# A change to a kernel

A Trainium2 kernel in raw Bass. Each change is traced through the code before it is run; then its result is given, and at the end why.

## The kernel

This version passes the check below.

~~~python
import concourse.bass as bass
from concourse import mybir
from contextlib import ExitStack
FP32 = mybir.dt.float32
FP32R = mybir.dt.float32r
I32 = mybir.dt.int32
ALU = mybir.AluOpType
ACT = mybir.ActivationFunctionType
AX = mybir.AxisListType
def afm_tower(nc, gnn, ids, tables, w1, b1, w2, b2, w3, attn_w, attn_b, out):
    P = 128
    B, D = gnn.shape
    F = len(tables)
    T = B // P
    K = (F - 1) // 2
    FX = F + K
    PAIRS = K * F
    HALF = PAIRS // 2
    GROUPS = 4
    STEPS = P // GROUPS
    ALL = T * STEPS
    COLS = GROUPS * PAIRS
    CHUNKS = 5
    SLOTS = CHUNKS
    WIDE, THIN = 424, 416
    EDGES = ([0, 424, 848, 1272, 1696, 2112], [0, 416, 840, 1264, 1688, 2112])
    assert EDGES[0][-1] == EDGES[1][-1] == COLS and ALL % 2 == 0
    H1, H2 = w1.shape[1], w2.shape[1]
    M1, M2 = H1 // P, H2 // P
    FU = 8
    XJ = -(-F // FU)
    I = F - 1
    QS = P // I
    FJ = 4
    FN = STEPS // FJ
    NATIVE_2 = (2, 5, 8, 11, 14, 17)
    NATIVE = [2 if S % STEPS in NATIVE_2 else 1 for S in range(ALL)]
    NATIVE[0], NATIVE[1] = 4, 3
    SPLIT = COLS - THIN
    INNER_BUFS, HI_BUFS, LO_BUFS, FM_BUFS = 3, 3, 2, 3
    RING = 3
    FIELDS_AT = (7, 10, 13, 16)
    XT_AT = (18, 20, 22, 24, 26)
    MLP_AT = (19, 21, 23)
    MAX_AT, EXP_AT, INV_AT, SCALE_AT, TURN_AT = 1, 2, 2, 3, 4
    PART_END = [STEPS * (t + 1) for t in range(T - 1)] + [ALL - FN, ALL]
    def part_at(S, after):
        return PART_END.index(S - after) if S - after in PART_END else None
    LAST_FIELDS_AT = (ALL - 3, ALL - 2)
    def jobs_of(S):
        t, s = divmod(S, STEPS)
        jobs = []
        if s in FIELDS_AT and t > 0:
            jobs.append(("fields", t - 1, FIELDS_AT.index(s)))
        if s in XT_AT and t + 1 < T:
            jobs.append(("x_t", t + 1, XT_AT.index(s)))
        if s in MLP_AT and t > 0:
            jobs.append(("mlp", t - 1, MLP_AT.index(s)))
        if S in LAST_FIELDS_AT:
            jobs.append(("fields", T - 1, LAST_FIELDS_AT.index(S)))
        return jobs
    units = [("x_t", 0, c) for c in range(XJ)]
    for S in range(ALL):
        pair, odd = divmod(S, 2)
        units += [("hidden", pair, j) for j in ((3, 4) if odd else (0, 1, 2))] + jobs_of(S)
    units += [("fields", T - 1, c) for c in (2, 3)] + [("mlp", T - 1, n) for n in range(3)]
    place = {u: n for n, u in enumerate(units)}
    ctx = ExitStack()
    with ctx:
        def sb(name, shape, dt=FP32):
            return ctx.enter_context(nc.sbuf_tensor(name, shape, dt))
        def pb(name, shape):
            return ctx.enter_context(nc.psum_tensor(name, shape, FP32))
        def sem(name):
            return ctx.enter_context(nc.semaphore(name))
        ids_all = sb("ids_all", [P, T, F], I32)
        x_rows = sb("x_rows", [P, F, D])
        xt = sb("xt", [D, 2, P, FX])
        inner = sb("inner", [D, INNER_BUFS, COLS])
        inner_hi = sb("inner_hi", [D, HI_BUFS, SPLIT], FP32R)
        inner_lo = sb("inner_lo", [D, LO_BUFS, SPLIT], FP32R)
        fm = sb("fm", [P, FM_BUFS, COLS])
        GB = 34 * (STEPS // 2 - 1) + 34
        gnn_blocks = sb("gnn_blocks", [P, GROUPS, GB])
        x_fields = sb("x_fields", [P, 2, FN, D])
        exp_pairs = sb("exp_pairs", [P, F * FX])
        attn = sb("attn", [P, I, I])
        attn_turned = sb("attn_turned", [P, STEPS, I])
        attn_t = sb("attn_t", [P, 2, QS, FN, I])
        w1_sb = sb("w1_sb", [P, 2, H1])
        w2_sb = sb("w2_sb", [P, M1, H2])
        w3_sb = sb("w3_sb", [P, M2])
        b1_sb = sb("b1_sb", [P, M1])
        b2_sb = sb("b2_sb", [P, M2])
        attn_wt = sb("attn_wt", [D, P])
        attn_wt_hi = sb("attn_wt_hi", [D, P], FP32R)
        attn_wt_lo = sb("attn_wt_lo", [D, P], FP32R)
        attn_b_sb = sb("attn_b_sb", [P, 1])
        gnn_t = sb("gnn_t", [P, B])
        pooled = sb("pooled", [D, P])
        h1 = sb("h1", [P, M1, P])
        h2 = sb("h2", [P, M2, P])
        y_row = sb("y_row", [1, P])
        ident = sb("ident", [P, P])
        neg_max = sb("neg_max", [P, 1])
        exp_sum = sb("exp_sum", [P, 1])
        inv_sum = sb("inv_sum", [P, 1])
        gnn_rows = x_fields[:, 0, 0:T, :]
        attn_w_rows = x_fields[:, 1, 0, :]
        weighted = attn[:].rearrange("p a b -> p (a b)").rearrange("p (b f) -> p b f", f=I)
        weighted_tail = inner[:, 0, 0:QS * FN * I].rearrange("p (b f) -> p b f", f=I)
        ring = [pb(f"ring{i}", [P, 2, 512]) for i in range(RING)]
        scores = pb("scores", [P, 2, 512])
        scores_v = scores[:, :, 0:HALF]
        x_dram = nc.dram_tensor("x_dram", (B, F, D), FP32, kind="Internal").ap()
        s_ids = sem("ids_loaded")
        s_gather = [sem(f"rows_gathered{c}") for c in range(XJ)]
        s_store = sem("rows_stored")
        s_fields = [sem(f"fields_loaded{i}") for i in range(2)]
        s_small = sem("small_inputs_loaded")
        s_weights = sem("mlp_weights_loaded")
        s_const = sem("constants_made")
        s_zero = sem("zeros_made")
        s_setup_t = sem("setup_transposed")
        s_setup = sem("setup_copied")
        s_blocks = sem("gnn_blocks_written")
        s_inner = sem("inner_ready")
        s_hi = sem("inner_hi_ready")
        s_lo = sem("inner_lo_ready")
        s_hidden = sem("hidden_ready")
        s_fm = sem("fm_ready")
        s_red = sem("two_steps_reduced")
        s_max = sem("max_ready")
        s_exp = sem("exp_ready")
        s_inv = sem("softmax_chain")
        s_repeat = sem("fields_repeated")
        s_attn = sem("attn_scaled")
        s_spread = [sem(f"attn_t_written{i}") for i in range(2)]
        s_tail_high = sem("tail_attn_high_rows_turned")
        s_tail_attn = sem("tail_attn_t_written")
        s_fields_done = sem("fields_filled")
        s_half = sem("half_of_last_fields_filled")
        s_mlp_done = sem("mlp_filled")
        s_xt_done = sem("x_t_filled")
        s_mlp_out = sem("mlp_evacuated")
        s_xt_out = sem("x_t_evacuated")
        s_weighted = sem("weighted_ready")
        s_pooled = sem("pooled_summed")
        s_half_weighted = sem("half_of_last_weighted_ready")
        s_half_pooled = sem("half_of_last_pooled_summed")
        s_pooled100 = sem("pooled_scaled")
        s_out = sem("out_stored")
        def slot(unit):
            return ring[place[unit] % RING]
        def taken_out(unit):
            kind, a, b = unit
            if kind == "hidden":
                return s_fm, SLOTS * a + b + 1
            if kind == "fields":
                return s_weighted, FJ * a + b + 1
            if kind == "mlp":
                return s_mlp_out, 3 * a + b + 1
            return s_xt_out, XJ * a + b + 1
        def fields_in(c):
            return min(FU, F - FU * c)
        def native_cols(S):
            return EDGES[S % 2][NATIVE[S]]
        def chunk_place(S, c):
            pair, odd = divmod(S, 2)
            j, h = divmod(CHUNKS * odd + c, 2)
            return slot(("hidden", pair, j)), h
        block = ctx.enter_context(nc.Block())
        @block.sync
        def _(sp):
            def load_fields(t, c, dst, signal):
                for q in range(QS):
                    first = t * P + QS * FN * c + q
                    rows = x_dram[first:first + QS * (FN - 1) + 1:QS, 1:F, :]
                    sp.dma_start(dst[q * I:(q + 1) * I], rows.rearrange("n f d -> f n d")).then_inc(signal, 16)
            def spread_attn(c):
                for q in range(QS):
                    own = slice(q * I, (q + 1) * I)
                    sp.dma_start(attn_t[own, c % 2, q], attn_turned[own, c * FN:(c + 1) * FN, :])\
                        .then_inc(s_spread[c % 2], 16)
            def store_rows(t):
                for c in range(XJ):
                    sp.wait_ge(s_gather[c], 16 * fields_in(c) * (t + 1))
                sp.dma_start(x_dram[t * P:(t + 1) * P, :, :], x_rows[:]).then_inc(s_store, 16)
            sp.dma_start(ids_all[:], ids.rearrange("(t p) f -> p t f", p=P)).then_inc(s_ids, 16)
            sp.dma_start(attn_w_rows, attn_w).then_inc(s_small, 16)
            sp.dma_start(gnn_rows, gnn.rearrange("(t p) a -> p t a", p=P)).then_inc(s_small, 16)
            sp.dma_start(attn_b_sb[:], attn_b.rearrange("(a n) -> a n", n=1), allow_slow_non_contiguous=True).then_inc(s_small, 16)
            sp.dma_start(w1_sb[:], w1[0:2 * P, :].rearrange("(k p) n -> p k n", p=P)).then_inc(s_weights, 16)
            sp.dma_start(h1[:].rearrange("p m b -> p (m b)"), w1[2 * P:3 * P, :]).then_inc(s_weights, 16)
            sp.dma_start(w2_sb[:], w2.rearrange("(k p) n -> p k n", p=P)).then_inc(s_weights, 16)
            sp.dma_start(w3_sb[:], w3.rearrange("(k p) n -> p (k n)", p=P), allow_slow_non_contiguous=True).then_inc(s_weights, 16)
            sp.dma_start(b1_sb[:], b1.rearrange("(m p) -> p m", p=P), allow_slow_non_contiguous=True).then_inc(s_weights, 16)
            sp.dma_start(b2_sb[:], b2.rearrange("(m p) -> p m", p=P), allow_slow_non_contiguous=True).then_inc(s_weights, 16)
            store_rows(0)
            store_rows(1)
            sp.wait_ge(s_setup_t, 2)
            sp.wait_ge(s_store, 16)
            load_fields(0, 0, x_fields[:, 0], s_fields[0])
            load_fields(0, 1, x_fields[:, 1], s_fields[1])
            for t in range(T - 1):
                sp.wait_ge(s_inv, 3 * (t + 1))
                spread_attn(0)
                spread_attn(1)
                for c in (2, 3):
                    sp.wait_ge(s_fields_done, FJ * t + c - 1)
                    load_fields(t, c, x_fields[:, c % 2], s_fields[c % 2])
                    spread_attn(c)
                if t + 2 < T:
                    store_rows(t + 2)
                sp.wait_ge(s_store, 16 * (t + 2))
                for c in (0, 1):
                    sp.wait_ge(s_fields_done, FJ * t + c + 3)
                    load_fields(t + 1, c, x_fields[:, c], s_fields[c])
            sp.wait_ge(s_inv, 3 * T)
            spread_attn(0)
            spread_attn(1)
            sp.wait_ge(s_fields_done, FJ * (T - 1) + 1)
            load_fields(T - 1, 2, x_fields[:, 0], s_fields[0])
            spread_attn(2)
            sp.wait_ge(s_fields_done, FJ * (T - 1) + 2)
            load_fields(T - 1, 3, x_fields[:, 1], s_fields[1])
            sp.wait_ge(s_out, 16 * T)
        @block.gpsimd
        def _(pool):
            def gather(t):
                for c in range(XJ):
                    if t > 0:
                        pool.wait_ge(s_xt_done, XJ * (t - 1) + c + 1)
                        pool.wait_ge(s_store, 16 * t)
                    for f in range(FU * c, FU * c + fields_in(c)):
                        nc.gpsimd.indirect_dma_start(
                            out=x_rows[:, f, :], out_offset=None, in_=tables[f],
                            in_offset=bass.IndirectOffsetOnAxis(ap=ids_all[:, t, f:f + 1], axis=0),
                        ).then_inc(s_gather[c], 16)
            nc.gpsimd.memset(ident[:], 1.0).then_inc(s_const, 1)
            pool.wait_ge(s_const, 1)
            nc.gpsimd.affine_select(out=ident[:], in_=ident[:], compare_op=ALU.is_equal, fill=0.0, base=0,
                                    pattern=[[-1, P]], channel_multiplier=1).then_inc(s_const, 1)
            pool.wait_ge(s_const, 2)
            pool.wait_ge(s_ids, 16)
            for t in range(T):
                gather(t)
        @block.scalar
        def _(act):
            def relu(pair, j):
                act.wait_ge(s_hidden, 2 * (SLOTS * pair + j + 1))
                S = 2 * pair
                if j == 0 and S >= FM_BUFS:
                    act.wait_ge(s_red, (S - FM_BUFS) // 2 + 1)
                if j == 2 and S + 1 >= FM_BUFS:
                    act.wait_ge(s_red, (S + 1 - FM_BUFS) // 2 + 1)
                n = THIN if j == 2 else WIDE
                at = [(S + c // CHUNKS) % FM_BUFS * COLS + EDGES[c // CHUNKS][c % CHUNKS] for c in (2 * j, 2 * j + 1)]
                first = fm[:, 0, 0:1]
                dst = bass.AP(tensor=first.tensor, offset=first.offset + at[0],
                              ap=[first.ap[0], [at[1] - at[0], 2], [1, n]])
                nc.scalar.activation(dst, slot(("hidden", pair, j))[:, :, 0:n], ACT.Relu,
                                     bias=attn_b_sb[:, 0:1]).then_inc(s_fm, 1)
            def round_inner(S):
                act.wait_ge(s_inner, S + 1)
                if S >= HI_BUFS:
                    act.wait_ge(s_hidden, CHUNKS * (S - HI_BUFS + 1))
                at = native_cols(S)
                nc.scalar.copy(inner_hi[:, S % HI_BUFS, 0:COLS - at], inner[:, S % INNER_BUFS, at:]).then_inc(s_hi, 1)
            def exps(p):
                act.wait_ge(s_max, p + 1)
                first = exp_pairs[:, 1:2]
                dst = bass.AP(tensor=first.tensor, offset=first.offset,
                              ap=[first.ap[0], [K // 2, 2], [1, K // 2], [FX + 1, F]])
                nc.scalar.activation(dst, scores_v.rearrange("b h (k i) -> b h k i", i=F), ACT.Exp,
                                     bias=neg_max[:, 0:1], accum_out=exp_sum[:, 0:1]).then_inc(s_exp, 1)
            def scale_attn(p):
                act.wait_ge(s_inv, 3 * p + 1)
                if p > 0:
                    act.wait_ge(s_pooled, FJ * p if p < T else FJ * T - 2)
                rows = I if p < T else K
                src = exp_pairs[:].rearrange("b (i c) -> b i c", c=FX)[:, 0:rows, 1:F]
                nc.scalar.activation(attn[:, 0:rows, :], src, ACT.Copy, scale=inv_sum[:, 0:1]).then_inc(s_attn, 1)
            def repeat(t, c):
                act.wait_ge(s_xt_out, XJ * t + c + 1)
                x = xt[:, t % 2]
                nc.scalar.copy(x[:, :, F + FU * c:F + FU * c + FU], x[:, :, FU * c:FU * c + FU]).then_inc(s_repeat, 1)
            def evacuate_xt(t, c):
                act.wait_ge(s_xt_done, XJ * t + c + 1)
                if t > 1:
                    act.wait_ge(s_weighted, FJ * (t - 1))
                n = fields_in(c)
                h = -(-n // 4)
                src = slot(("x_t", t, c))[:, 0:h, 0:min(n, 4) * P].rearrange("p h (f b) -> p b (h f)", b=P)
                dst = xt[:, t % 2, :, FU * c:FU * c + n]
                nc.scalar.copy(dst, src).then_inc(s_xt_out, 1)
            def evacuate_mlp(t, n):
                act.wait_ge(s_mlp_done, 3 * t + n + 1)
                src = slot(("mlp", t, n))
                if n < 2:
                    m, b, h = ((M1, b1_sb, h1), (M2, b2_sb, h2))[n]
                    for i in range(m - 1):
                        nc.scalar.activation(h[:, i, :], src[:, 0, i * P:(i + 1) * P], ACT.Relu, bias=b[:, i:i + 1])
                    nc.scalar.activation(h[:, m - 1, :], src[:, 0, (m - 1) * P:m * P], ACT.Relu, bias=b[:, m - 1:m])\
                        .then_inc(s_mlp_out, 1)
                    return
                if t > 0:
                    act.wait_ge(s_out, 16 * t)
                nc.scalar.copy(y_row[:], src[0:1, 0, 0:P]).then_inc(s_mlp_out, 1)
                act.wait_ge(s_mlp_out, 3 * t + 3)
                act.dma_start(out[t * P:(t + 1) * P, :].rearrange("b n -> n b"), y_row[:]).then_inc(s_out, 16)
            act.wait_ge(s_small, 48)
            act.wait_ge(s_weights, 96)
            act.wait_ge(s_setup, 3)
            nc.scalar.copy(attn_wt_hi[:], attn_wt[:]).then_inc(s_setup, 1)
            for c in range(XJ):
                evacuate_xt(0, c)
                if c < K // FU:
                    repeat(0, c)
            round_inner(0)
            round_inner(1)
            for S in range(ALL):
                t, s = divmod(S, STEPS)
                relu(S // 2, 2 if S % 2 else 0)
                if part_at(S, EXP_AT) is not None:
                    exps(part_at(S, EXP_AT))
                if S + 2 < ALL:
                    round_inner(S + 2)
                if part_at(S, SCALE_AT) is not None:
                    scale_attn(part_at(S, SCALE_AT))
                relu(S // 2, 3 if S % 2 else 1)
                if S % 2:
                    relu(S // 2, 4)
                for kind, of, c in jobs_of(S):
                    if kind == "x_t":
                        evacuate_xt(of, c)
                    if kind == "mlp":
                        evacuate_mlp(of, c)
                if t + 1 < T and s - 1 in XT_AT[0:K // FU]:
                    repeat(t + 1, XT_AT.index(s - 1))
            exps(T)
            scale_attn(T)
            act.wait_ge(s_tail_high, 2)
            act.wait_ge(s_inv, 3 * (T + 1))
            act.wait_ge(s_fields_done, FJ * T - 2)
            for q in range(QS // 2):
                own = slice(q * I, (q + 1) * I)
                nc.scalar.copy(attn_t[own, (FJ - 1) % 2, q], attn_turned[own, (FJ - 1) * FN:, :]).then_inc(s_tail_attn, 1)
            for n in range(3):
                evacuate_mlp(T - 1, n)
        @block.vector
        def _(dve):
            def product(S):
                if S >= INNER_BUFS:
                    dve.wait_ge(s_lo, S - INNER_BUFS + 1)
                    dve.wait_ge(s_hidden, CHUNKS * (S - INNER_BUFS) + NATIVE[S - INNER_BUFS])
                t, s = divmod(S, STEPS)
                x = xt[:, t % 2, GROUPS * s:GROUPS * (s + 1), :]
                a = x[:, :, 0:F]
                part, sample, field = a.ap
                a = bass.AP(tensor=a.tensor, offset=a.offset, ap=[part, sample, [0, K], field])
                b = x[:, :, 1:1 + F]
                b = bass.AP(tensor=b.tensor, offset=b.offset, ap=[part, sample, [1, K], field])
                dst = inner[:, S % INNER_BUFS].rearrange("d (g k f) -> d g k f", g=GROUPS, k=K)
                nc.vector.tensor_tensor(dst, a, b, ALU.mult).then_inc(s_inner, 1)
            def rest_of_inner(S):
                dve.wait_ge(s_hi, S + 1)
                if S >= LO_BUFS:
                    dve.wait_ge(s_hidden, CHUNKS * (S - LO_BUFS + 1))
                at = native_cols(S)
                nc.vector.tensor_tensor(inner_lo[:, S % LO_BUFS, 0:COLS - at], inner[:, S % INNER_BUFS, at:],
                                        inner_hi[:, S % HI_BUFS, 0:COLS - at].bitcast(FP32), ALU.subtract).then_inc(s_lo, 1)
            def gnn_block(t):
                g = gnn_t[:, t * P:(t + 1) * P].rearrange("a (s j) -> a j s", j=GROUPS)
                low = gnn_blocks[:, :, 0:34 * (STEPS // 2 - 1) + 1:34]
                high = gnn_blocks[:, :, 32:32 + 33 * (STEPS // 2 - 1) + 1:33]
                nc.vector.tensor_scalar(low, g[:, :, 0:STEPS // 2], 1.0, None, ALU.mult)
                src = bass.AP(tensor=g.tensor, offset=g[:, :, STEPS - 1:STEPS].offset,
                              ap=[g.ap[0], g.ap[1], [-g.ap[2][0], STEPS // 2]])
                nc.vector.tensor_scalar(high, src, 1.0, None, ALU.mult).then_inc(s_blocks, 1)
            def row_max(p):
                dve.wait_ge(s_red, PART_END[p] // 2)
                nc.vector.tensor_reduce(neg_max[:, 0:1], scores_v, AX.XY, ALU.max, negate=True).then_inc(s_max, 1)
            def invert_sum(p):
                dve.wait_ge(s_exp, p + 1)
                nc.vector.reciprocal(inv_sum[:, 0:1], exp_sum[:, 0:1]).then_inc(s_inv, 1)
            def add_far(p):
                dve.wait_ge(s_attn, p + 1)
                pairs = exp_pairs[:].rearrange("b (i c) -> b i c", c=FX)
                far = attn[:, 0:K, K:I]
                nc.vector.scalar_tensor_tensor(far, pairs[:, K + 1:F, F:FX].rearrange("b j i -> b i j"), inv_sum[:, 0:1],
                                               far, ALU.mult, ALU.add).then_inc(s_inv, 1)
                dve.wait_ge(s_inv, 3 * p + 2)
            def turn_attn(p):
                add_far(p)
                nc.vector.transpose(attn_turned[:].rearrange("p n i -> p i n"), attn[:]).then_inc(s_inv, 1)
            def turn_last_attn():
                turned = attn_turned[:].rearrange("p n i -> p i n")
                src = exp_pairs[:].rearrange("b (i c) -> b i c", c=FX)[:, K:I, 1:F]
                dve.wait_ge(s_inv, 3 * T + 1)
                nc.vector.tensor_scalar(attn[:, K:I, :], src, inv_sum[:, 0:1], None, ALU.mult).then_inc(s_tail_high, 1)
                dve.wait_ge(s_tail_high, 1)
                dve.wait_ge(s_spread[0], 16 * QS * (FJ // 2 * (T - 1) + 2))
                nc.vector.transpose(turned[:, K:I, :], attn[:, K:I, :]).then_inc(s_tail_high, 1)
                add_far(T)
                nc.vector.transpose(turned[:, 0:K, :], attn[:, 0:K, :]).then_inc(s_inv, 1)
            def weigh(t, c):
                dve.wait_ge(s_fields_done, FJ * t + c + 1)
                if c > 0:
                    dve.wait_ge(s_pooled, FJ * t + c)
                own = slice(QS * FN * c, QS * FN * (c + 1))
                y = slot(("fields", t, c))[:].rearrange("d h c -> d (h c)").rearrange("d (b f) -> d b f", f=I)
                dst = weighted if (t, c) != (T - 1, 2) else weighted_tail
                nc.vector.tensor_tensor(dst, y, xt[:, t % 2, own, 0:I], ALU.mult).then_inc(s_weighted, 1)
            def sum_weighted(t, c):
                own = slice(QS * FN * c, QS * FN * (c + 1))
                dve.wait_ge(s_weighted, FJ * t + c + 1)
                if c == 0 and t > 0:
                    dve.wait_ge(s_mlp_done, 3 * (t - 1) + 1)
                src = weighted if (t, c) != (T - 1, 2) else weighted_tail
                nc.vector.tensor_reduce(pooled[:, own], src, AX.X, ALU.add).then_inc(s_pooled, 1)
                if c == FJ - 1:
                    dve.wait_ge(s_pooled, FJ * (t + 1))
                    nc.vector.tensor_scalar(pooled[:], pooled[:], 100.0, None, ALU.mult).then_inc(s_pooled100, 1)
            def last_weighted_sum():
                first, half = P - QS * FN, QS * FN // 2
                y = slot(("fields", T - 1, FJ - 1))
                for h in range(2):
                    own = slice(first + h * half, first + (h + 1) * half)
                    part = weighted[:, h * half:(h + 1) * half, :]
                    if h == 0:
                        dve.wait_ge(s_half, 1)
                    else:
                        dve.wait_ge(s_fields_done, FJ * T)
                    nc.vector.tensor_tensor(part, y[:, h, :].rearrange("d (b f) -> d b f", f=I), xt[:, (T - 1) % 2, own, 0:I],
                                            ALU.mult).then_inc(s_half_weighted if h == 0 else s_weighted, 1)
                    if h == 0:
                        dve.wait_ge(s_half_weighted, 1)
                    else:
                        dve.wait_ge(s_weighted, FJ * T)
                    nc.vector.tensor_reduce(pooled[:, own], part, AX.X, ALU.add)\
                        .then_inc(s_half_pooled if h == 0 else s_pooled, 1)
                    if h == 0:
                        sum_weighted(T - 1, 2)
                dve.wait_ge(s_half_pooled, 1)
                dve.wait_ge(s_pooled, FJ * T)
                nc.vector.tensor_scalar(pooled[:], pooled[:], 100.0, None, ALU.mult).then_inc(s_pooled100, 1)
            nc.vector.memset(gnn_blocks[:], 0.0).then_inc(s_zero, 1)
            nc.vector.memset(exp_pairs[:], 0.0).then_inc(s_zero, 1)
            nc.vector.memset(attn_t[:], 0.0).then_inc(s_zero, 1)
            dve.wait_ge(s_setup_t, 1)
            nc.vector.tensor_copy(gnn_t[:].rearrange("a (h b) -> a h b", h=2), ring[0][:]).then_inc(s_setup, 1)
            dve.wait_ge(s_setup_t, 2)
            nc.vector.tensor_copy(attn_wt[:], ring[1][:, 0, 0:P]).then_inc(s_setup, 2)
            dve.wait_ge(s_setup, 4)
            nc.vector.tensor_tensor(attn_wt_lo[:], attn_wt[:], attn_wt_hi[:].bitcast(FP32), ALU.subtract).then_inc(s_setup, 1)
            dve.wait_ge(s_zero, 3)
            dve.wait_ge(s_weights, 96)
            nc.vector.tensor_tensor(w1_sb[:, 0, :], w1_sb[:, 0, :], h1[:].rearrange("p m b -> p (m b)"), ALU.add)\
                .then_inc(s_setup, 1)
            gnn_block(0)
            dve.wait_ge(s_xt_out, XJ)
            dve.wait_ge(s_repeat, K // FU)
            product(0)
            product(1)
            rest_of_inner(0)
            product(2)
            for S in range(ALL):
                t, s = divmod(S, STEPS)
                if S + 1 < ALL:
                    rest_of_inner(S + 1)
                weighs = [job for job in (jobs_of(S - 1) if S > 0 else []) if job[0] == "fields"]
                for _, of, c in weighs:
                    weigh(of, c)
                if part_at(S, TURN_AT) is not None:
                    turn_attn(part_at(S, TURN_AT))
                if S + 3 < ALL:
                    if (S + 3) % STEPS == 0:
                        dve.wait_ge(s_xt_out, XJ * (t + 2))
                        dve.wait_ge(s_repeat, K // FU * (t + 2))
                    product(S + 3)
                for _, of, c in weighs:
                    sum_weighted(of, c)
                if part_at(S, MAX_AT) is not None:
                    row_max(part_at(S, MAX_AT))
                if s == MAX_AT and t > 0:
                    gnn_block(t)
                if part_at(S, INV_AT) is not None:
                    invert_sum(part_at(S, INV_AT))
            row_max(T)
            invert_sum(T)
            turn_last_attn()
            dve.wait_ge(s_inv, 3 * (T + 1))
            dve.wait_ge(s_tail_high, 2)
            dve.wait_ge(s_fields_done, FJ * T - 2)
            for q in range(QS // 2, QS):
                own = slice(q * I, (q + 1) * I)
                nc.vector.tensor_copy(attn_t[own, (FJ - 1) % 2, q], attn_turned[own, (FJ - 1) * FN:, :]).then_inc(s_tail_attn, 1)
            weigh(T - 1, 2)
            last_weighted_sum()
        @block.tensor
        def _(pe):
            def claim(unit):
                n = place[unit] - RING
                if n >= 0:
                    pe.wait_ge(*taken_out(units[n]))
            def hidden(S):
                pe.wait_ge(s_inner, S + 1)
                for c in range(CHUNKS):
                    begin, end = EDGES[S % 2][c:c + 2]
                    bank, h = chunk_place(S, c)
                    dst = bank[:, h, 0:end - begin]
                    if h == 0:
                        claim(("hidden", S // 2, (CHUNKS * (S % 2) + c) // 2))
                    if c < NATIVE[S]:
                        nc.tensor.matmul(dst, attn_wt[:], inner[:, S % INNER_BUFS, begin:end], start=True, stop=True)\
                            .then_inc(s_hidden, 1)
                        continue
                    if c == NATIVE[S]:
                        pe.wait_ge(s_lo, S + 1)
                    at = begin - native_cols(S)
                    hi, lo = inner_hi[:, S % HI_BUFS, at:at + end - begin], inner_lo[:, S % LO_BUFS, at:at + end - begin]
                    nc.tensor.matmul(dst, attn_wt_lo[:], hi, start=True, stop=False)
                    nc.tensor.matmul(dst, attn_wt_hi[:], lo, start=False, stop=False)
                    nc.tensor.matmul(dst, attn_wt_hi[:], hi, start=False, stop=True).then_inc(s_hidden, 1)
            def block_of(s, j):
                k = min(s, STEPS - 1 - s)
                at = 34 * k if s == k else 33 * k + 32
                return gnn_blocks[:, j, at - s:at - s + STEPS]
            def reduce_steps(S0, last_pair=False):
                t, s0 = divmod(S0, STEPS)
                if S0 in PART_END:
                    pe.wait_ge(s_exp, PART_END.index(S0) + 1)
                if s0 == 0:
                    pe.wait_ge(s_blocks, t + 1)
                pe.wait_ge(s_fm, SLOTS * (S0 // 2) + (3 if last_pair else SLOTS))
                for S in (S0, S0 + 1):
                    if last_pair and S > S0:
                        pe.wait_ge(s_fm, SLOTS * (S0 // 2 + 1))
                    s = S % STEPS
                    for h in range(2):
                        for j in range(GROUPS):
                            at = j * PAIRS + h * HALF
                            last = nc.tensor.matmul(scores[I * j:I * j + I, h, 0:HALF], block_of(s, j),
                                                    fm[:, S % FM_BUFS, at:at + HALF], start=s == 0, stop=s == STEPS - 1,
                                                    skip_group_check=True)
                last.then_inc(s_red, 1)
            def transpose_x(t, c):
                pe.wait_ge(s_gather[c], 16 * fields_in(c) * (t + 1))
                claim(("x_t", t, c))
                to = slot(("x_t", t, c))
                for n in range(fields_in(c)):
                    last = nc.tensor.transpose(to[:, n // 4, n % 4 * P:(n % 4 + 1) * P], x_rows[:, FU * c + n, :], ident[:])
                last.then_inc(s_xt_done, 1)
            def fields(t, c):
                claim(("fields", t, c))
                bank = slot(("fields", t, c))
                own, x = attn_t[:, c % 2], x_fields[:, c % 2]
                pe.wait_ge(s_fields[c % 2], 16 * QS * (FJ // 2 * t + c // 2 + 1))
                if (t, c) != (T - 1, FJ - 1):
                    pe.wait_ge(s_spread[c % 2], 16 * QS * (FJ // 2 * t + c // 2 + 1))
                else:
                    pe.wait_ge(s_tail_attn, QS)
                for n in range(FN):
                    h, to = divmod(n * QS * I, 512)
                    last = nc.tensor.matmul(bank[:, h, to:to + QS * I], x[:, n, :], own[:, :, n, :], start=True, stop=True)
                    if (t, c) == (T - 1, FJ - 1) and n == FN // 2 - 1:
                        last.then_inc(s_half, 1)
                last.then_inc(s_fields_done, 1)
            def mlp(t, n):
                claim(("mlp", t, n))
                bank = slot(("mlp", t, n))
                if n == 0:
                    for m in range(M1):
                        nc.tensor.matmul(bank[:, 0, m * P:(m + 1) * P], w1_sb[:, 0, m * P:(m + 1) * P],
                                         gnn_t[:, t * P:(t + 1) * P], start=m == 0, stop=False, skip_group_check=True)
                    pe.wait_ge(s_pooled100, t + 1)
                    for m in range(M1):
                        last = nc.tensor.matmul(bank[:, 0, m * P:(m + 1) * P], w1_sb[:, 1, m * P:(m + 1) * P],
                                                pooled[:], start=False, stop=True, skip_group_check=True)
                if n == 1:
                    pe.wait_ge(s_mlp_out, 3 * t + 1)
                    for m in range(M2):
                        for k in range(M1):
                            last = nc.tensor.matmul(bank[:, 0, m * P:(m + 1) * P], w2_sb[:, k, m * P:(m + 1) * P], h1[:, k, :],
                                                    start=k == 0, stop=k == M1 - 1)
                if n == 2:
                    pe.wait_ge(s_mlp_out, 3 * t + 2)
                    for k in range(M2):
                        last = nc.tensor.matmul(bank[0:1, 0, 0:P], w3_sb[:, k:k + 1], h2[:, k, :],
                                                start=k == 0, stop=k == M2 - 1)
                last.then_inc(s_mlp_done, 1)
            def keep_clock(n):
                for _ in range(n):
                    nc.tensor.matmul(scores[:, 0, 0:HALF], attn_wt[:], fm[:, 0, 0:HALF], start=True, stop=True)
            pe.wait_ge(s_const, 2)
            pe.wait_ge(s_small, 48)
            for i in range(T):
                last = nc.tensor.transpose(ring[0][:, i // 4, i % 4 * P:(i % 4 + 1) * P], gnn_rows[:, i, :], ident[:])
            last.then_inc(s_setup_t, 1)
            nc.tensor.transpose(ring[1][:, 0, 0:P], attn_w_rows, ident[:]).then_inc(s_setup_t, 1)
            pe.wait_ge(s_setup, 6)
            pe.wait_ge(s_weights, 96)
            for c in range(XJ):
                transpose_x(0, c)
            pe.wait_ge(s_zero, 3)
            for S in range(ALL):
                hidden(S)
                for kind, of, c in jobs_of(S):
                    if kind == "fields":
                        fields(of, c)
                    if kind == "x_t":
                        transpose_x(of, c)
                    if kind == "mlp":
                        mlp(of, c)
                if S >= 2 and S % 2 == 0:
                    reduce_steps(S - 2)
            reduce_steps(ALL - 2, True)
            fields(T - 1, 2)
            pe.wait_ge(s_exp, T + 1)
            keep_clock(6)
            fields(T - 1, 3)
            keep_clock(4)
            for n in range(3):
                mlp(T - 1, n)
                if n < 2:
                    keep_clock(3)
def kernel(**inputs):
    import numpy as _np
    import concourse.bacc as _bacc
    from concourse import mybir as _mybir
    from concourse.bass_utils import run_bass_kernel_spmd as _run
    nc = _bacc.Bacc("TRN2", target_bir_lowering=False, num_devices=1)
    arrays = {}
    def given(name):
        a = _np.ascontiguousarray(inputs[name])
        arrays[f"in_{name}"] = a
        return nc.dram_tensor(f"in_{name}", a.shape, _mybir.dt.from_np(a.dtype), kind="ExternalInput").ap()
    fields = inputs["ids"].shape[1]
    args = [given("r_gnn_feature"), given("ids"), [given(f"tbl_{f}") for f in range(fields)]]
    args += [given(n) for n in ("W_top1", "b_top1", "W_top2", "b_top2", "W_top3", "L0_rec_attn_W", "L0_rec_attn_b")]
    out = nc.dram_tensor("out_y", (inputs["ids"].shape[0], 1), FP32, kind="ExternalOutput").ap()
    afm_tower(nc, *args, out)
    r = _run(nc, [arrays], core_ids=[0])
    return r.results[0]["out_y"]
~~~

## The check

Each version is built for the chip and then run in the instruction-level simulator with its race detector on. The run must end, and the outputs must be finite and agree with the reference within bounds. A version can fail by a data race, a semaphore race, a deadlock, NaN or inf, wrong values, a read of memory that it has not written, or a refusal by the build. The simulator fills memory that was never written with NaN and refuses most reads of bytes that still belong to an earlier tile. The race detector takes semaphore waits and drains, with what follows from them, as order. Queue order serves between TensorE's matmuls and transposes, except in the row-tile case below; on another engine it does not order a compute instruction's write after an earlier compute instruction's read, whatever the distance. It also counts as data races, when nothing orders them, two engines on one PSUM bank and 32-partition quadrant, reads included; two matmuls from different row tiles of one tiling mode into one bank and quadrant; and two Pool instructions in which different Q7 cores both read or both write the same 16 partitions, the cores being counted from each operand's start partition. A wait on an engine's compute instruction covers its earlier compute instructions. Most reads of SBUF or PSUM bytes last written under another tensor's name are refused, padding included.

## Change 1, to the kernel above

~~~diff
--- before.py
+++ after.py
@@ -33,11 +33,15 @@
     QS = P // I
     FJ = 4
     FN = STEPS // FJ
-    NATIVE_2 = (2, 5, 8, 11, 14, 17)
-    NATIVE = [2 if S % STEPS in NATIVE_2 else 1 for S in range(ALL)]
-    NATIVE[0], NATIVE[1] = 4, 3
-    SPLIT = COLS - THIN
-    INNER_BUFS, HI_BUFS, LO_BUFS, FM_BUFS = 3, 3, 2, 3
+    NATIVE_1 = (2, 3, 5, 6, 9, 10, 12, 13, 15, 16, 18, 19)
+    NATIVE = [1 if S % STEPS in NATIVE_1 else 0 for S in range(ALL)]
+    FIRST = 2
+    for S in range(FIRST):
+        NATIVE[S] = CHUNKS
+    LAST = CHUNKS - 1
+    SPLIT = COLS - min(EDGES[S % 2][NATIVE[S]] for S in range(ALL))
+    INNER_BUFS, HI_BUFS, FM_BUFS = 4, 3, 3
+    DMA_BUFS, STORE_AT, SPREAD_AT = 3, 18, 5
     RING = 3
     FIELDS_AT = (7, 10, 13, 16)
     XT_AT = (18, 20, 22, 24, 26)
@@ -47,6 +51,9 @@
     def part_at(S, after):
         return PART_END.index(S - after) if S - after in PART_END else None
     LAST_FIELDS_AT = (ALL - 3, ALL - 2)
+    def gathers_of(S):
+        t, s = divmod(S + 5, STEPS)
+        return t + 1, [f for f in range(F) if f * 2 // 3 == s] if t + 1 < T else []
     def jobs_of(S):
         t, s = divmod(S, STEPS)
         jobs = []
@@ -76,9 +83,10 @@
         ids_all = sb("ids_all", [P, T, F], I32)
         x_rows = sb("x_rows", [P, F, D])
         xt = sb("xt", [D, 2, P, FX])
-        inner = sb("inner", [D, INNER_BUFS, COLS])
+        plain = sb("products", [D, INNER_BUFS, COLS])
+        inner = nc.alloc_sbuf_tensor_at("low_parts", [D, INNER_BUFS, COLS], FP32R, offset=nc.sbuf_base - INNER_BUFS * COLS * 4)
+        inner_lo_dma = sb("inner_lo_dma", [D, DMA_BUFS, WIDE], FP32R)
         inner_hi = sb("inner_hi", [D, HI_BUFS, SPLIT], FP32R)
-        inner_lo = sb("inner_lo", [D, LO_BUFS, SPLIT], FP32R)
         fm = sb("fm", [P, FM_BUFS, COLS])
         GB = 34 * (STEPS // 2 - 1) + 34
         gnn_blocks = sb("gnn_blocks", [P, GROUPS, GB])
@@ -89,26 +97,25 @@
         attn_t = sb("attn_t", [P, 2, QS, FN, I])
         w1_sb = sb("w1_sb", [P, 2, H1])
         w2_sb = sb("w2_sb", [P, M1, H2])
-        w3_sb = sb("w3_sb", [P, M2])
-        b1_sb = sb("b1_sb", [P, M1])
-        b2_sb = sb("b2_sb", [P, M2])
         attn_wt = sb("attn_wt", [D, P])
         attn_wt_hi = sb("attn_wt_hi", [D, P], FP32R)
-        attn_wt_lo = sb("attn_wt_lo", [D, P], FP32R)
-        attn_b_sb = sb("attn_b_sb", [P, 1])
+        attn_wt_hi_neg = sb("attn_wt_hi_neg", [D, P], FP32R)
+        attn_wt_lo_neg = sb("attn_wt_lo_neg", [D, P], FP32R)
         gnn_t = sb("gnn_t", [P, B])
         pooled = sb("pooled", [D, P])
-        h1 = sb("h1", [P, M1, P])
-        h2 = sb("h2", [P, M2, P])
-        y_row = sb("y_row", [1, P])
         ident = sb("ident", [P, P])
-        neg_max = sb("neg_max", [P, 1])
-        exp_sum = sb("exp_sum", [P, 1])
-        inv_sum = sb("inv_sum", [P, 1])
+        ends = [0, M2, M1 + M2, M1 + 2 * M2, M1 + 2 * M2 + 1, M1 + 2 * M2 + 2, M1 + 2 * M2 + 3, M1 + 2 * M2 + 4]
+        assert ends[-1] <= F
+        w3_sb, b1_sb, b2_sb, attn_b_sb, neg_max, exp_sum, inv_sum = (
+            exp_pairs[:, I * FX + a:I * FX + b] for a, b in zip(ends, ends[1:]))
         gnn_rows = x_fields[:, 0, 0:T, :]
         attn_w_rows = x_fields[:, 1, 0, :]
-        weighted = attn[:].rearrange("p a b -> p (a b)").rearrange("p (b f) -> p b f", f=I)
-        weighted_tail = inner[:, 0, 0:QS * FN * I].rearrange("p (b f) -> p b f", f=I)
+        spare = attn[:].rearrange("p a b -> p (a b)")
+        weighted = spare.rearrange("p (b f) -> p b f", f=I)
+        h1 = spare[:, 0:H1].rearrange("p (m b) -> p m b", b=P)
+        h2 = spare[:, H1:H1 + H2].rearrange("p (m b) -> p m b", b=P)
+        y_row = spare[0:1, H1 + H2:H1 + H2 + P]
+        weighted_tail = plain[:, 0, 0:QS * FN * I].rearrange("p (b f) -> p b f", f=I)
         ring = [pb(f"ring{i}", [P, 2, 512]) for i in range(RING)]
         scores = pb("scores", [P, 2, 512])
         scores_v = scores[:, :, 0:HALF]
@@ -127,6 +134,9 @@
         s_inner = sem("inner_ready")
         s_hi = sem("inner_hi_ready")
         s_lo = sem("inner_lo_ready")
+        s_copied = [sem(f"last_chunk_copied{i}") for i in range(DMA_BUFS)]
+        s_added = [sem(f"last_chunk_hi_taken_off{i}") for i in range(DMA_BUFS)]
+        s_wt_neg = sem("negative_weights_ready")
         s_hidden = sem("hidden_ready")
         s_fm = sem("fm_ready")
         s_red = sem("two_steps_reduced")
@@ -163,6 +173,10 @@
             return s_xt_out, XJ * a + b + 1
         def fields_in(c):
             return min(FU, F - FU * c)
+        def split_steps(S):
+            return S - FIRST + 1
+        def dma_turn(S):
+            return 16 * len(range(S, FIRST - 1, -DMA_BUFS))
         def native_cols(S):
             return EDGES[S % 2][NATIVE[S]]
         def chunk_place(S, c):
@@ -182,6 +196,13 @@
                     own = slice(q * I, (q + 1) * I)
                     sp.dma_start(attn_t[own, c % 2, q], attn_turned[own, c * FN:(c + 1) * FN, :])\
                         .then_inc(s_spread[c % 2], 16)
+            def copy_last(S):
+                sp.wait_ge(s_inner, S + 1)
+                if S >= FIRST + DMA_BUFS:
+                    sp.wait_ge(s_hidden, CHUNKS * (S - DMA_BUFS + 1))
+                begin, end = EDGES[S % 2][LAST], EDGES[S % 2][LAST + 1]
+                sp.dma_start(inner_lo_dma[:, S % DMA_BUFS, 0:end - begin].bitcast(FP32),
+                             plain[:, S % INNER_BUFS, begin:end]).then_inc(s_copied[S % DMA_BUFS], 16)
             def store_rows(t):
                 for c in range(XJ):
                     sp.wait_ge(s_gather[c], 16 * fields_in(c) * (t + 1))
@@ -197,28 +218,33 @@
             sp.dma_start(b1_sb[:], b1.rearrange("(m p) -> p m", p=P), allow_slow_non_contiguous=True).then_inc(s_weights, 16)
             sp.dma_start(b2_sb[:], b2.rearrange("(m p) -> p m", p=P), allow_slow_non_contiguous=True).then_inc(s_weights, 16)
             store_rows(0)
-            store_rows(1)
             sp.wait_ge(s_setup_t, 2)
             sp.wait_ge(s_store, 16)
             load_fields(0, 0, x_fields[:, 0], s_fields[0])
             load_fields(0, 1, x_fields[:, 1], s_fields[1])
-            for t in range(T - 1):
-                sp.wait_ge(s_inv, 3 * (t + 1))
-                spread_attn(0)
-                spread_attn(1)
-                for c in (2, 3):
-                    sp.wait_ge(s_fields_done, FJ * t + c - 1)
-                    load_fields(t, c, x_fields[:, c % 2], s_fields[c % 2])
-                    spread_attn(c)
-                if t + 2 < T:
-                    store_rows(t + 2)
-                sp.wait_ge(s_store, 16 * (t + 2))
-                for c in (0, 1):
-                    sp.wait_ge(s_fields_done, FJ * t + c + 3)
-                    load_fields(t + 1, c, x_fields[:, c], s_fields[c])
-            sp.wait_ge(s_inv, 3 * T)
-            spread_attn(0)
-            spread_attn(1)
+            copy_last(FIRST)
+            for S in range(ALL):
+                t, s = divmod(S, STEPS)
+                part = part_at(S, SPREAD_AT)
+                if S == ALL - FN + TURN_AT:
+                    part = T - 1
+                if part is not None:
+                    sp.wait_ge(s_inv, 3 * (part + 1))
+                    spread_attn(0)
+                    spread_attn(1)
+                if S + 3 < ALL:
+                    copy_last(S + 3)
+                for c in range(FJ):
+                    if s == FIELDS_AT[c] + 1 and t > 0:
+                        sp.wait_ge(s_fields_done, FJ * (t - 1) + c + 1)
+                        if c < 2:
+                            load_fields(t - 1, c + 2, x_fields[:, c % 2], s_fields[c % 2])
+                            spread_attn(c + 2)
+                        else:
+                            sp.wait_ge(s_store, 16 * (t + 1))
+                            load_fields(t, c - 2, x_fields[:, c % 2], s_fields[c % 2])
+                if s == STORE_AT and t + 1 < T:
+                    store_rows(t + 1)
             sp.wait_ge(s_fields_done, FJ * (T - 1) + 1)
             load_fields(T - 1, 2, x_fields[:, 0], s_fields[0])
             spread_attn(2)
@@ -227,24 +253,36 @@
             sp.wait_ge(s_out, 16 * T)
         @block.gpsimd
         def _(pool):
-            def gather(t):
-                for c in range(XJ):
-                    if t > 0:
-                        pool.wait_ge(s_xt_done, XJ * (t - 1) + c + 1)
-                        pool.wait_ge(s_store, 16 * t)
-                    for f in range(FU * c, FU * c + fields_in(c)):
-                        nc.gpsimd.indirect_dma_start(
-                            out=x_rows[:, f, :], out_offset=None, in_=tables[f],
-                            in_offset=bass.IndirectOffsetOnAxis(ap=ids_all[:, t, f:f + 1], axis=0),
-                        ).then_inc(s_gather[c], 16)
+            def gather(t, f):
+                c = f // FU
+                if t > 0:
+                    pool.wait_ge(s_xt_done, XJ * (t - 1) + c + 1)
+                    pool.wait_ge(s_store, 16 * t)
+                nc.gpsimd.indirect_dma_start(
+                    out=x_rows[:, f, :], out_offset=None, in_=tables[f],
+                    in_offset=bass.IndirectOffsetOnAxis(ap=ids_all[:, t, f:f + 1], axis=0),
+                ).then_inc(s_gather[c], 16)
+            def take_off_hi(S):
+                pool.wait_ge(s_hi, split_steps(S))
+                at, begin, end = native_cols(S), EDGES[S % 2][LAST], EDGES[S % 2][LAST + 1]
+                pool.wait_ge(s_copied[S % DMA_BUFS], dma_turn(S))
+                nc.gpsimd.dma_start(inner_lo_dma[:, S % DMA_BUFS, 0:end - begin].bitcast(FP32),
+                                    inner_hi[:, S % HI_BUFS, begin - at:end - at].bitcast(FP32), accum_op=ALU.add)\
+                    .then_inc(s_added[S % DMA_BUFS], 16)
             nc.gpsimd.memset(ident[:], 1.0).then_inc(s_const, 1)
             pool.wait_ge(s_const, 1)
             nc.gpsimd.affine_select(out=ident[:], in_=ident[:], compare_op=ALU.is_equal, fill=0.0, base=0,
                                     pattern=[[-1, P]], channel_multiplier=1).then_inc(s_const, 1)
             pool.wait_ge(s_const, 2)
             pool.wait_ge(s_ids, 16)
-            for t in range(T):
-                gather(t)
+            for f in range(F):
+                gather(0, f)
+            for S in range(-5, ALL):
+                if 0 <= S and S + 2 < ALL:
+                    take_off_hi(S + 2)
+                t, some = gathers_of(S)
+                for f in some:
+                    gather(t, f)
         @block.scalar
         def _(act):
             def relu(pair, j):
@@ -266,7 +304,8 @@
                 if S >= HI_BUFS:
                     act.wait_ge(s_hidden, CHUNKS * (S - HI_BUFS + 1))
                 at = native_cols(S)
-                nc.scalar.copy(inner_hi[:, S % HI_BUFS, 0:COLS - at], inner[:, S % INNER_BUFS, at:]).then_inc(s_hi, 1)
+                nc.scalar.activation(inner_hi[:, S % HI_BUFS, 0:COLS - at], plain[:, S % INNER_BUFS, at:], ACT.Copy, scale=-1.0)\
+                    .then_inc(s_hi, 1)
             def exps(p):
                 act.wait_ge(s_max, p + 1)
                 first = exp_pairs[:, 1:2]
@@ -278,6 +317,7 @@
                 act.wait_ge(s_inv, 3 * p + 1)
                 if p > 0:
                     act.wait_ge(s_pooled, FJ * p if p < T else FJ * T - 2)
+                    act.wait_ge(s_out, 16 * min(p, T - 1))
                 rows = I if p < T else K
                 src = exp_pairs[:].rearrange("b (i c) -> b i c", c=FX)[:, 0:rows, 1:F]
                 nc.scalar.activation(attn[:, 0:rows, :], src, ACT.Copy, scale=inv_sum[:, 0:1]).then_inc(s_attn, 1)
@@ -313,12 +353,11 @@
             act.wait_ge(s_weights, 96)
             act.wait_ge(s_setup, 3)
             nc.scalar.copy(attn_wt_hi[:], attn_wt[:]).then_inc(s_setup, 1)
+            nc.scalar.activation(attn_wt_hi_neg[:], attn_wt[:], ACT.Copy, scale=-1.0).then_inc(s_wt_neg, 1)
             for c in range(XJ):
                 evacuate_xt(0, c)
                 if c < K // FU:
                     repeat(0, c)
-            round_inner(0)
-            round_inner(1)
             for S in range(ALL):
                 t, s = divmod(S, STEPS)
                 relu(S // 2, 2 if S % 2 else 0)
@@ -352,8 +391,7 @@
         def _(dve):
             def product(S):
                 if S >= INNER_BUFS:
-                    dve.wait_ge(s_lo, S - INNER_BUFS + 1)
-                    dve.wait_ge(s_hidden, CHUNKS * (S - INNER_BUFS) + NATIVE[S - INNER_BUFS])
+                    dve.wait_ge(s_hidden, CHUNKS * (S - INNER_BUFS + 1))
                 t, s = divmod(S, STEPS)
                 x = xt[:, t % 2, GROUPS * s:GROUPS * (s + 1), :]
                 a = x[:, :, 0:F]
@@ -361,15 +399,13 @@
                 a = bass.AP(tensor=a.tensor, offset=a.offset, ap=[part, sample, [0, K], field])
                 b = x[:, :, 1:1 + F]
                 b = bass.AP(tensor=b.tensor, offset=b.offset, ap=[part, sample, [1, K], field])
-                dst = inner[:, S % INNER_BUFS].rearrange("d (g k f) -> d g k f", g=GROUPS, k=K)
+                dst = plain[:, S % INNER_BUFS].rearrange("d (g k f) -> d g k f", g=GROUPS, k=K)
                 nc.vector.tensor_tensor(dst, a, b, ALU.mult).then_inc(s_inner, 1)
             def rest_of_inner(S):
-                dve.wait_ge(s_hi, S + 1)
-                if S >= LO_BUFS:
-                    dve.wait_ge(s_hidden, CHUNKS * (S - LO_BUFS + 1))
-                at = native_cols(S)
-                nc.vector.tensor_tensor(inner_lo[:, S % LO_BUFS, 0:COLS - at], inner[:, S % INNER_BUFS, at:],
-                                        inner_hi[:, S % HI_BUFS, 0:COLS - at].bitcast(FP32), ALU.subtract).then_inc(s_lo, 1)
+                dve.wait_ge(s_hi, split_steps(S))
+                at, end = native_cols(S), EDGES[S % 2][LAST]
+                nc.vector.tensor_tensor(inner[:, S % INNER_BUFS, at:end], plain[:, S % INNER_BUFS, at:end],
+                                        inner_hi[:, S % HI_BUFS, 0:end - at].bitcast(FP32), ALU.add).then_inc(s_lo, 1)
             def gnn_block(t):
                 g = gnn_t[:, t * P:(t + 1) * P].rearrange("a (s j) -> a j s", j=GROUPS)
                 low = gnn_blocks[:, :, 0:34 * (STEPS // 2 - 1) + 1:34]
@@ -446,14 +482,14 @@
                 dve.wait_ge(s_pooled, FJ * T)
                 nc.vector.tensor_scalar(pooled[:], pooled[:], 100.0, None, ALU.mult).then_inc(s_pooled100, 1)
             nc.vector.memset(gnn_blocks[:], 0.0).then_inc(s_zero, 1)
-            nc.vector.memset(exp_pairs[:], 0.0).then_inc(s_zero, 1)
+            nc.vector.memset(exp_pairs[:, 0:I * FX], 0.0).then_inc(s_zero, 1)
             nc.vector.memset(attn_t[:], 0.0).then_inc(s_zero, 1)
             dve.wait_ge(s_setup_t, 1)
             nc.vector.tensor_copy(gnn_t[:].rearrange("a (h b) -> a h b", h=2), ring[0][:]).then_inc(s_setup, 1)
             dve.wait_ge(s_setup_t, 2)
             nc.vector.tensor_copy(attn_wt[:], ring[1][:, 0, 0:P]).then_inc(s_setup, 2)
             dve.wait_ge(s_setup, 4)
-            nc.vector.tensor_tensor(attn_wt_lo[:], attn_wt[:], attn_wt_hi[:].bitcast(FP32), ALU.subtract).then_inc(s_setup, 1)
+            nc.vector.tensor_tensor(attn_wt_lo_neg[:], attn_wt_hi[:].bitcast(FP32), attn_wt[:], ALU.subtract).then_inc(s_setup, 1)
             dve.wait_ge(s_zero, 3)
             dve.wait_ge(s_weights, 96)
             nc.vector.tensor_tensor(w1_sb[:, 0, :], w1_sb[:, 0, :], h1[:].rearrange("p m b -> p (m b)"), ALU.add)\
@@ -463,11 +499,10 @@
             dve.wait_ge(s_repeat, K // FU)
             product(0)
             product(1)
-            rest_of_inner(0)
             product(2)
             for S in range(ALL):
                 t, s = divmod(S, STEPS)
-                if S + 1 < ALL:
+                if FIRST <= S + 1 < ALL:
                     rest_of_inner(S + 1)
                 weighs = [job for job in (jobs_of(S - 1) if S > 0 else []) if job[0] == "fields"]
                 for _, of, c in weighs:
@@ -513,16 +548,20 @@
                     if h == 0:
                         claim(("hidden", S // 2, (CHUNKS * (S % 2) + c) // 2))
                     if c < NATIVE[S]:
-                        nc.tensor.matmul(dst, attn_wt[:], inner[:, S % INNER_BUFS, begin:end], start=True, stop=True)\
+                        nc.tensor.matmul(dst, attn_wt[:], plain[:, S % INNER_BUFS, begin:end], start=True, stop=True)\
                             .then_inc(s_hidden, 1)
                         continue
                     if c == NATIVE[S]:
-                        pe.wait_ge(s_lo, S + 1)
+                        pe.wait_ge(s_lo, split_steps(S))
+                    if c == LAST:
+                        pe.wait_ge(s_added[S % DMA_BUFS], dma_turn(S))
                     at = begin - native_cols(S)
-                    hi, lo = inner_hi[:, S % HI_BUFS, at:at + end - begin], inner_lo[:, S % LO_BUFS, at:at + end - begin]
-                    nc.tensor.matmul(dst, attn_wt_lo[:], hi, start=True, stop=False)
+                    hi, lo = inner_hi[:, S % HI_BUFS, at:at + end - begin], inner[:, S % INNER_BUFS, begin:end]
+                    if c == LAST:
+                        lo = inner_lo_dma[:, S % DMA_BUFS, 0:end - begin]
+                    nc.tensor.matmul(dst, attn_wt_lo_neg[:], hi, start=True, stop=False)
                     nc.tensor.matmul(dst, attn_wt_hi[:], lo, start=False, stop=False)
-                    nc.tensor.matmul(dst, attn_wt_hi[:], hi, start=False, stop=True).then_inc(s_hidden, 1)
+                    nc.tensor.matmul(dst, attn_wt_hi_neg[:], hi, start=False, stop=True).then_inc(s_hidden, 1)
             def block_of(s, j):
                 k = min(s, STEPS - 1 - s)
                 at = 34 * k if s == k else 33 * k + 32
@@ -600,6 +639,7 @@
             last.then_inc(s_setup_t, 1)
             nc.tensor.transpose(ring[1][:, 0, 0:P], attn_w_rows, ident[:]).then_inc(s_setup_t, 1)
             pe.wait_ge(s_setup, 6)
+            pe.wait_ge(s_wt_neg, 1)
             pe.wait_ge(s_weights, 96)
             for c in range(XJ):
                 transpose_x(0, c)
~~~

### Trace

1. The diff in order.
- Constants: NATIVE becomes 0/1, or 5 for S<2; SPLIT, INNER_BUFS=4, DMA_BUFS=3, STORE_AT, SPREAD_AT=5; LO_BUFS goes.
- gathers_of spreads gathers over steps.
- `plain` ("products") and `inner` ("low_parts") share bytes; inner_lo_dma is new, inner_lo goes.
- Small vectors move into the last row of exp_pairs; h1, h2, y_row move into attn.
- New semaphores s_copied[3], s_added[3], s_wt_neg; helpers split_steps, dma_turn.
- SP: copy_last, and a per-step loop for spreads, field loads and stores.
- Pool: gather per field, take_off_hi by accumulating DMA.
- ACT: negated hi, an s_out wait in scale_attn, attn_wt_hi_neg.
- DVE: product waits all five chunks, rest_of_inner adds, shorter memset, negated low weight.
- PE: reads of plain/inner/inner_lo_dma, new waits.

2. Shapes. COLS=2112 gives PAIRS=528, F=33, K=16, FX=49, I=32, QS=4. gnn_t is copied from ring[0] of 1024 columns, so B=1024, T=8, STEPS=32, ALL=256, FN=8, FJ=4.

3. Do the aliased names mix? rest_of_inner(S) writes `inner[:, S % 4, at:end]` and PE reads that range as `inner`. Native chunks lie below `at` and are read as plain; the last chunk is copied from plain, at or above `end`. rest_of_inner waits s_hi, so the ACT read of plain is over. product(S) waits s_hidden 5(S-3), meaning step S-4 is finished, and PE had waited s_lo and s_added for it. No name is crossed.

4. inner_lo_dma. For S=2: s_copied[2]=16, s_added[2]=16. For S=5: copy_last waits s_hidden 15 (step 2 done), then 32 and 32. For S=255: slot 0, behind step 252. Each accumulate waits for its copy, and PE waits for each accumulate, so neither semaphore has two open rounds. inner_hi(S) waits step S-3, whose DVE and DMA readers PE had waited for. Clean.

5. Signs. hi is stored as -hi, lo = x-hi, and attn_wt_lo_neg = w_hi-w. The three products are w_lo·hi, w_hi·lo and w_hi·hi. The sum is as before.

6. exp_pairs row 32 begins at 1568. exps writes index 1+8h+k+50i; for i=32 that is 1601 to 1616, columns 33 to 48. The small vectors take columns below 33. add_far reads columns 33 to 48 of row 32, all written by exps. The shorter memset leaves no hole.

7. attn sharing. evacuate_mlp(t,0) follows s_pooled100, so weighted is consumed. scale_attn(p) waits s_out 16·min(p,7); scale_attn(1) at S=67 follows mlp(0) at S=51 to 55. The setup use of h1 ends before DVE's invert_sum(0), which scale_attn(0) waits for. Ordered.

8. Gathers and stores. Tile 1 is gathered at S=-5 to 16, transposed from S=18, and stored by SP at S=18. Tile 2's gather at S=27 waits s_store 32. Before each, Pool needs only take_off_hi(S+2), which depends on step S+2's product, rounding and copy; SP issued that copy in iteration S-1. No cycle.

9. Space. With H1=512 and H2=256 (the sizes are not printed; both fit the bank and attn slices): 1056+16896+50176+33792+5088+25344+25344+8704+8192+6468+4096+4096+8192+4096+4096+2048+4096+512+512 = 212804 bytes, 28 more with padding to 32, against about 208 KiB. It fits narrowly on those sizes.

10. SP loop, middle tile. Part 0: PART_END[0]=32, spread at S=37 after s_inv 3 (turned by DVE at S=36). PE's fields(0,0) at S=39 waits s_spread[0] 64. At S=40 SP waits s_fields_done 1, then loads and spreads c=2. fields(0,2) at S=45 waits 128. Each spread into a slot follows the fields call that read it.

11. SP loop, last tile. PART_END is [32, 64, ..., 224, 248, 256]. `part = part_at(S, SPREAD_AT)` is followed by `if S == ALL - FN + TURN_AT: part = T - 1`. At S=252, 252-5=247 is not in the list, and 256-8+4=252 sets part=7: wait s_inv 24, spread_attn(0), spread_attn(1). At S=253, 253-5=248 is in the list at index 7, so part=7 again. s_inv is already 24, and both spreads are issued a second time. Does anything suppress one? The only condition is `if part is not None`; nothing does. The removed code spread this part once.

12. Is the second set ordered behind the first? Between them SP runs copy_last(255), which waits s_inner 256 and s_hidden 5·253. Neither depends on s_spread; PE's first wait on this round is in fields(7,0), after hidden(253). So two DMAs from SP write the same bytes of `attn_t[own, 0, q]` with no semaphore between them. The Trainium skill's DMA page states that two DMAs on one engine or queue are not ordered and that only the completion semaphore orders them.

13. Follow-ons. fields(7,0) waits s_spread[0] ≥ 64·15=960, which the first set alone can meet (896+64), so PE reads attn_t while the second set may be writing. The duplicates bring the count to 1024, which is also the threshold of fields(7,2) and of `dve.wait_ge(s_spread[0], 16 * QS * (FJ // 2 * (T - 1) + 2))`; both can pass before spread_attn(2) lands. Those waits become ambiguous too.

14. Weighing. The ring, alias and accumulate protocols close. The duplicate spread of part 7 is unconditional, and its write-after-write overlap comes on every schedule, ahead of the ambiguous semaphore waits at fields(7,0) and later. Since the repeated bytes are equal at first, wrong values are secondary. The forecast is a data race on attn_t, with a semaphore race as the nearest alternative.

Verdict before the run: it fails with a data race (chance of passing: 6 in 100).

### Result

The version failed with a data race.

~~~text
RaceCondition: Single-core race (core 0)
WRITE(attn_t) without proper synchronization with prior op READ(attn_t) which is PE instruction #6238, but this WRITE is only synchronized with PE instructions through #6206. The current op is SDMA packets on HWDGE queue of SP (qSPDynamicHW) engines 0,1,2,3,4,5,6,7,8,9,10,11,12,13,14,15 (#512 on engine 0).
Prior Instruction I-15121 :  PE Matmult wait:S[attn_t_written0]>=960 out=[dt.float32@ring1_set:[[1024, 128], [1, 128]]] in=[dt.float32@attn_t_set:[[2048, 128], [256, 4], [1, 32]], dt.float32@x_fields_set:[[2048, 128], [1, 128]]] start_tensor_calc=True stop_tensor_calc=True tile_size=(128, 128) tile_position=(0, 0) 
Current Instruction I-1163 :  SP DMACopy wait:S[softmax_chain]>=24 out=[dt.float32@attn_t_set:[[2048, 32], [1, 256]]] in=[dt.float32@attn_turned_set:[[1024, 32], [1, 256]]] queue=qSPDynamicHW mode=Copy oob_is_err=True cce_op=AluOpType.bypass single_packet=False ant_dge_precooked=False  update:S[attn_t_written0]+=16
~~~

## Why change 1 failed

Another version passed the same check. Against the failing version:

~~~diff
--- before.py
+++ after.py
@@ -226,6 +226,8 @@
             for S in range(ALL):
                 t, s = divmod(S, STEPS)
                 part = part_at(S, SPREAD_AT)
+                if part == T - 1:
+                    part = None
                 if S == ALL - FN + TURN_AT:
                     part = T - 1
                 if part is not None:
~~~

Part 7 is spread twice. `PART_END` is 32 to 224, then 248 and 256. In iteration 252, `if S == ALL - FN + TURN_AT:` sets `part = T - 1`. In iteration 253, `part_at(S, SPREAD_AT)` gives 7 again, because 253-5=248. `s_inv` is already 24, so SP reissues both spreads.

PE's `fields(7,0)` waits `s_spread[0]` ≥ 960 (896+64), which the first set meets. The second set's last tie to PE is `copy_last(255)`, with `s_hidden` 5·253=1265, the end of `hidden(252)`. After #6206 come 16 matmuls of `reduce_steps(250)` and 15 of `hidden(253)`, so #6238 is the first matmul of `fields(7,0)`. Nothing orders I-1163 after that read. Both sets' first DMA carries wait 24; the second is the likely I-1163, since the first precedes the read.

The added `if part == T - 1: part = None` drops the trigger at 253 and keeps the one at 252. That cures it: one set remains.

A chip is exposed too. The reissued bytes are equal, but the count reaches 1024 early, so `fields(7,2)` can pass before `spread_attn(2)` lands and use stale attention. `turn_last_attn` can likewise overwrite `attn_turned` under that spread's read. The deciding rule, that only waits and drains, with what follows from them, order a DMA's write after an engine's read, is in the description of the check; the schedule comes from the code. Harm was not run.

The trace in hindsight. Steps 11 and 12 decided it: the double trigger at 252 and 253, with only `copy_last(255)` between. Step 13 named the reported pair, PE reading `attn_t` while the second set may write.

Step 14 names the "write-after-write overlap", "on every schedule"; the message names the READ by PE #6238 as the prior op. Whether the two sets overlap in time depends on the wait for `s_hidden` 1265.

The other counts recompute: 960, 1024, 212804 bytes. Step 9 rested on guessed H1 and H2; since the version was built and ran, the space doubt is settled. The ambiguous counts of step 13, its second fault, are absent from the passing version, since one set per part remains.

To carry over. When straight-line DMA issues are folded into a step loop with a special case for the last part, list every step at which each part fires, and check each semaphore threshold against the number of issues.
